# A change to a kernel

A Trainium2 kernel in Tile for eight cores. Each change is traced through the code before it is run; then its result is given, and at the end why.

## The inputs

From the reference program:

~~~python
kernel_name = 'mk_decoder_postln_d1_seqx_r4_aee5e3'
~~~

The reference program's inputs, by name, type and shape, before any split over the cores:

~~~text
x: bfloat16 [8, 256, 256]
ctx_1024: bfloat16 [8, 256, 256]
L0_attn_A_log: bfloat16 [256, 16]
L0_attn_W_B: bfloat16 [16, 256]
L0_attn_W_C: bfloat16 [256, 16]
L0_attn_D_skip: bfloat16 [256]
L0_attn_log_dt: bfloat16 [256]
L0_attn_W_in: bfloat16 [512, 256]
L0_attn_b_in: bfloat16 [512]
L0_attn_W_out: bfloat16 [256, 256]
L0_attn_b_out: bfloat16 [256]
L0_attn_ln_g: bfloat16 [256]
L0_attn_ln_b: bfloat16 [256]
L0_xattn_igate_w: bfloat16 [8, 768]
L0_xattn_igate_b: bfloat16 [8]
L0_xattn_fgate_w: bfloat16 [8, 768]
L0_xattn_fgate_b: bfloat16 [8]
L0_xattn_norm_w: bfloat16 [256]
L0_ffn_gate_w: bfloat16 [6, 256]
L0_ffn_gate_b: bfloat16 [6]
L0_ffn_ew1: bfloat16 [6, 256, 256]
L0_ffn_ew2: bfloat16 [6, 256, 256]
L0_ffn_ew3: bfloat16 [6, 256, 256]
L0_ffn_fc1: bfloat16 [256, 256]
L0_ffn_fc2: bfloat16 [256, 256]
L0_ffn_fc3: bfloat16 [256, 256]
~~~

## The kernel

This version passes the check below.

~~~python
import math
import numpy as np
import concourse.bass as bass
import concourse.tile as tile
from concourse import mybir
BF = mybir.dt.bfloat16
FH = mybir.dt.float16
F32 = mybir.dt.float32
ALU = mybir.AluOpType
AF = mybir.ActivationFunctionType
X = mybir.AxisListType.X
def input_shard_spec():
    b = (("core_a", "core_b", "hbm"), None, None)
    return {"x": b, "ctx_1024": b}
def _consts():
    import ml_dtypes
    p = np.arange(128)
    bf = ml_dtypes.bfloat16
    h16 = np.float16
    cat = lambda *a: np.concatenate([np.ascontiguousarray(x).view(np.uint16) for x in a], 1).view(bf)
    idn = (p[:, None] == p[None, :]).astype(np.float32)
    flip = ((p[:, None] // 32 == p[None, :] // 32) & (p[:, None] % 32 + p[None, :] % 32 == 31)).astype(h16)
    tau = np.concatenate([-8.0 * np.arange(32), -1.0 * np.arange(8)])[None, :].repeat(128, 0)
    dm = np.zeros((128, 4, 16))
    for g in range(4):
        dm[p, g, 4 * g + p // 32] = 1.0
    caus = (np.arange(32)[None, :] + p[:, None] % 32 >= 31).astype(h16)
    one = cat(idn.astype(bf), flip, tau.astype(bf), dm.reshape(128, 64).astype(bf), caus)
    up = (np.arange(256)[None, :] >= p[:, None]).astype(h16)
    neg = np.where(p[None, :] >= p[:, None], 0.0, -30000.0).astype(bf)
    hm = (p[:, None] // 32 == np.arange(4)[None, :]).astype(bf)
    two = cat(idn.astype(h16), -idn.astype(h16), up, neg, (2 * idn).astype(bf), hm)
    s8 = np.zeros((72, 1024))
    s8[64:72] = np.repeat(np.eye(8), 128, axis=1)
    s8[0:8] = -s8[64:72]
    s8[32:40] = -s8[64:72]
    s8 = s8.astype(bf)
    return one, two, s8
def kernel(tc, ins, outs):
    nc = tc.nc
    V, S, P, T = nc.vector, nc.scalar, nc.gpsimd, nc.tensor
    I = {k.replace("L0_", ""): v for k, v in ins.items()}
    out = outs[0]
    scratch = nc.dram_tensor("toep_scratch", [32 + 16 * 256], FH)
    c1, c2, c3 = _consts()
    c1d, c2d, c3d = (nc.inline_tensor(c, f"kconst{i}") for i, c in enumerate((c1, c2, c3)))
    with tc.sbuf_pool(name="cst", bufs=1) as cp, tc.sbuf_pool(name="wrk", bufs=1) as wp, tc.sbuf_pool(
        name="rot", bufs=3
    ) as rp, tc.psum_pool(name="ps", bufs=5) as pp, tc.psum_pool(name="pf", bufs=2) as pf, tc.psum_pool(name="pj", bufs=1) as pj:
        def sb(shape, dt, name):
            return wp.tile(shape, dt, name=name)
        def ps(shape, dt, name):
            return pp.tile(shape, dt, name=name, tag="ps")
        def ps2(shape, dt, name):
            return pf.tile(shape, dt, name=name, tag="pf")
        with tc.manual_schedule():
            o_sb = body(nc, tc, I, scratch, (c1d, c2d, c3d), cp, sb, rp, ps, ps2, pj)
        every = cp.tile([128, 8, 512], BF, name="every")
        mine = o_sb[:].rearrange("p c d -> p (c d)")
        with tc.collective(replica_groups=[list(range(8))], shared_outs=[every[:]], sems=1) as cc:
            (recv,) = cc.sems
            cc.remote_dma_broadcast_einops(every[:], mine, remote_sem=recv, repeat="R p f -> S p R f")
            cc.wait_inc(recv, 16, acquire=[every[:]])
        nc.sync.dma_start(
            out=out[:, :, :].rearrange("r (c p) d -> p r c d", p=128),
            in_=every[:].rearrange("p r (c d) -> p r c d", c=2),
        )
def body(nc, tc, I, scratch, cdram, cp, sb, rp, ps, ps2, pj):
    V, S, P, T = nc.vector, nc.scalar, nc.gpsimd, nc.tensor
    Q, A = nc.sync, nc.scalar
    def load(q, name, shape, src, dt=BF):
        t = cp.tile(shape, dt, name=name)
        q.dma_start(out=t[:], in_=src)
        return t
    def load_t(name, src):
        t = cp.tile([128, src.shape[1] // 128, src.shape[0]], BF, name=name)
        Q.dma_start_transpose(out=t[:], in_=src)
        return t
    tokv = lambda a: a[0, :, :].rearrange("(c p) d -> p c d", p=128)
    mat = lambda a: a[:, :].rearrange("(c p) d -> p c d", p=128)
    S.preload_act_table_set("natural_log_exp_and_others")
    alog = load(Q, "alog", [128, 2, 16], I["attn_A_log"][:, :].rearrange("(c p) s -> p c s", p=128))
    ldt = load(Q, "ldt", [128, 2], I["attn_log_dt"][:].rearrange("(c p) -> p c", p=128))
    x_sb = load(Q, "x_sb", [128, 2, 256], tokv(I["x"]))
    cst = load(Q, "cst", [128, 392], cdram[0][:, :])
    vec = cp.tile([5, 256], BF, name="vec")
    for i, n in enumerate(["attn_ln_g", "attn_ln_b", "attn_D_skip"]):
        P.dma_start(out=vec[i : i + 1, :], in_=I[n][:].unsqueeze(0))
    P.dma_start(out=vec[3:5, :], in_=I["attn_b_in"][:].rearrange("(r d) -> r d", r=2))
    winT = load_t("winT", I["attn_W_in"][:, :])
    wb = load(Q, "wb", [16, 256], I["attn_W_B"][:, :])
    cst2 = load(Q, "cst2", [128, 772], cdram[1][:, :])
    zpad = cp.tile([1, 32], FH, name="zpad")
    V.memset(zpad[:], 0.0)
    Q.dma_start(out=scratch[0:32].unsqueeze(0), in_=zpad[:])
    ctx = load(Q, "ctx", [128, 2, 256], tokv(I["ctx_1024"]))
    wc = load(Q, "wc", [128, 2, 16], I["attn_W_C"][:, :].rearrange("(c p) s -> p c s", p=128))
    order = [6, 0, 1, 2, 3, 4, 5]
    wS = [cp.tile([128, 2, 256], BF, name=f"wS{k}") for k in range(3)]
    wE = [cp.tile([128, 2, 1536], BF, name=f"wE{k}") for k in range(3)]
    def wT(e, k, dc, lo, n):
        return wS[k][:, dc, lo : lo + n] if e == 6 else wE[k][:, dc, 256 * e + lo : 256 * e + lo + n]
    idb = cst[:, 0:128]
    flp = cst[:, 128:256].bitcast(FH)
    tau = cst[:, 256:296]
    dmask = cst[:, 296:360].rearrange("p (g s) -> p g s", g=4)
    caus = cst[:, 360:392].bitcast(FH)
    idh = cst2[:, 0:128].bitcast(FH)
    idn = cst2[:, 128:256].bitcast(FH)
    upw = cst2[:, 256:512].bitcast(FH)
    neg = cst2[:, 512:640]
    two = cst2[:, 640:768]
    hmask = cst2[:, 768:772]
    def cpy(e, o, i):
        if e is S:
            S.copy(out=o, in_=i)
        else:
            e.tensor_copy(out=o, in_=i)
    jk = cp.tile([128, 512], BF, name="jk")
    V.memset(jk[:], 0.0)
    def ps3(shape, dt, name):
        return pj.tile(shape, dt, name=name, tag="pj")
    def warm(n):
        jp = ps3([128, 512], F32, "jp")
        for _ in range(n):
            T.matmul(jp[:], jk[:, 0:128], jk[:], start=True, stop=True)
    def ln_rs(mv, name):
        rs = sb([128, 2], F32, name + "_rs")
        S.activation(out=rs[:], in_=mv[:, :, 1], func=AF.Ln, bias=eps5[:])
        S.activation(out=rs[:], in_=rs[:], func=AF.Exp, scale=-0.5)
        return rs
    def ln_stat(mv, c, src, name):
        st = sb([128, 6], F32, f"{name}{c}_st")
        V.bn_stats(out=st[:], in_=src)
        return lambda: V.bn_aggr(out=mv[:, c, :], in_=st[:])
    def ln_stats(mv, srcs, name):
        for f in [ln_stat(mv, c, s, name) for c, s in enumerate(srcs)]:
            f()
    def ln_apply(o, src, mv, rs, c):
        V.tensor_scalar(out=o, in0=src, scalar1=mv[:, c, 0:1], scalar2=rs[:, c : c + 1], op0=ALU.subtract, op1=ALU.mult)
    eps5 = cp.tile([128, 1], F32, name="eps5")
    V.memset(eps5[:], 1e-5)
    ones16 = cp.tile([128, 16], F32, name="ones16")
    V.memset(ones16[:], 1.0 / 256)
    big = cp.tile([72, 256], BF, name="big")
    V.memset(big[:], 3e38)
    lg8 = cp.tile([128, 2, 8], F32, name="lg8")
    V.memset(lg8[:], -1e30)
    lnb = sb([128, 1], F32, "lnb")
    V.memset(lnb[:], 0.5 * math.log(32.0))
    ngs = cp.tile([128, 256], BF, name="ngs")
    V.memset(ngs[:], 0.0)
    V.memset(ngs[64:72, :], 1.0)
    sel = cp.tile([128, 8, 128], BF, name="sel")
    V.memset(sel[64:128], 0.0)
    nm = sb([128, 256], BF, "nm")
    V.memset(nm[:], 0.0)
    xmT = sb([128, 256], FH, "xmT")
    V.memset(xmT[:], 0.0)
    wcT = sb([128, 256], BF, "wcT")
    V.memset(wcT[:], 0.0)
    geT = sb([128, 2, 128], BF, "geT")
    V.memset(geT[:], 0.0)
    rt = [cp.tile([128, 4, 128], BF, name=f"rt{k}") for k in range(4)]
    avg = cp.tile([128, 128], BF, name="avg")
    V.memset(avg[:], 1.0 / 128)
    vaug = sb([128, 2, 8, 65], FH, "vaug")
    V.memset(vaug[:, :, :, 32], 1.0)
    onesb = cp.tile([128, 128], BF, name="onesb")
    V.memset(onesb[:], 1.0)
    warm(9)
    mv0 = sb([128, 2, 2], F32, "ln0_mv")
    lac = sb([128, 2, 17], F32, "lac")
    ela = sb([128, 2, 17], F32, "ela")
    earg = sb([128, 2, 16, 40], F32, "earg")
    pta = sb([128, 2, 16, 32], FH, "pta")
    ptb = sb([128, 2, 16, 8], FH, "ptb")
    V.tensor_scalar(out=lac[:, :, 16], in0=ldt[:], scalar1=math.log(1e-4), scalar2=0.0, op0=ALU.max, op1=ALU.min)
    V.scalar_tensor_tensor(out=lac[:, :, 0:16], in0=alog[:], scalar=30.0, in1=lac[:, :, 16:17].to_broadcast([128, 2, 16]), op0=ALU.min, op1=ALU.add)
    S.activation(out=ela[:], in_=lac[:], func=AF.Exp)
    V.tensor_scalar(out=ela[:, :, 0:16], in0=ela[:, :, 0:16], scalar1=-math.log(1e-8), scalar2=1e-8, op0=ALU.min, op1=ALU.max)
    for c in range(2):
        (V, P)[c].tensor_tensor(
            out=earg[:, c],
            in0=ela[:, c, 0:16].unsqueeze(2).to_broadcast([128, 16, 40]),
            in1=tau.unsqueeze(1).to_broadcast([128, 16, 40]),
            op=ALU.mult,
        )
    ln_stats(mv0, [x_sb[:, 0, :], x_sb[:, 1, :]], "ln0")
    S.activation(out=pta[:, 0], in_=earg[:, 0, :, 0:32], func=AF.Exp)
    S.activation(out=ptb[:, 0], in_=earg[:, 0, :, 32:40], func=AF.Exp)
    S.activation(out=pta[:, 1], in_=earg[:, 1, :, 0:32], func=AF.Exp)
    S.activation(out=ptb[:, 1], in_=earg[:, 1, :, 32:40], func=AF.Exp)
    wps = ps([128, 2, 16], BF, "wps")
    for c in range(2):
        T.transpose(wps[:, c, :], wb[:, c * 128 : c * 128 + 128], idb[0:16, 0:16])
    wbT = sb([128, 2, 16], BF, "wbT")
    V.tensor_copy(out=wbT[:], in_=wps[:])
    aps_ = ps([128, 4, 4, 8], F32, "aps")
    for c in range(2):
        for g in range(4):
            T.matmul(aps_[:, g], pta[:, c, 4 * g : 4 * g + 4, :], ptb[:, c, 4 * g : 4 * g + 4, :], start=c == 0 and g == 0, stop=c == 1, skip_group_check=True)
    a_sb = sb([128, 4, 8], FH, "a_sb")
    for s in range(4):
        r = slice(32 * s, 32 * s + 32)
        V.tensor_scalar(out=a_sb[r], in0=aps_[r, :, s, :], scalar1=1.0 / 256, scalar2=None, op0=ALU.mult)
    Q.dma_start(out=bass.AP(scratch, 32, [[8, 128], [1024, 4], [1, 8]]), in_=a_sb[:])
    ctxT = load_t("ctxT", I["ctx_1024"][0, :, :])
    gw = cp.tile([16, 768], BF, name="gw")
    Q.dma_start(out=gw[0:8, :], in_=I["xattn_igate_w"][:, :])
    Q.dma_start(out=gw[8:16, :], in_=I["xattn_fgate_w"][:, :])
    toep = cp.tile([128, 4, 256], FH, name="toep")
    for s in range(4):
        Q.dma_start(out=toep[32 * s : 32 * s + 32], in_=bass.AP(scratch, 256 * s + 1, [[1, 32], [1024, 4], [1, 256]]))
    woutT = load_t("woutT", I["attn_W_out"][:, :])
    wout = load(Q, "wout", [128, 2, 256], mat(I["attn_W_out"]))
    xT = load_t("xT", I["x"][0, :, :])
    mgw = load(Q, "mgw", [6, 256], I["ffn_gate_w"][:, :])
    mgb = load(Q, "mgb", [128, 6], I["ffn_gate_b"][:].partition_broadcast(128))
    for k in range(3):
        Q.dma_start_transpose(out=wS[k][:], in_=I[f"ffn_fc{k + 1}"][:, :])
    for k in range(3):
        Q.dma_start_transpose(out=wE[k][:], in_=I[f"ffn_ew{(1, 3, 2)[k]}"][:, :, :].rearrange("e i d -> (e i) d"))
    vps = ps([128, 2, 6], BF, "vps")
    for c in range(2):
        T.transpose(vps[:, c, 0:5], vec[:, c * 128 : c * 128 + 128], idb[0:5, 0:5])
    vc = sb([128, 2, 5], F32, "vcols")
    V.tensor_copy(out=vc[:], in_=vps[:, :, 0:5])
    LG, LB, DSK, BI0, BI1 = range(5)
    rs0 = ln_rs(mv0, "ln0")
    xh = sb([128, 2, 256], FH, "xh")
    for c in range(2):
        ln_apply(xh[:, c, :], x_sb[:, c, :], mv0, rs0, c)
    vec2 = load(P, "vec2", [128, 2], I["attn_b_out"][:].rearrange("(c p) -> p c", p=128))
    xps = ps([128, 2, 256], FH, "xps")
    for c in range(2):
        for dc in range(2):
            T.transpose(xps[:, dc, c * 128 : c * 128 + 128], xh[:, c, dc * 128 : dc * 128 + 128], flp)
    xnT = sb([128, 2, 256], FH, "xnT")
    for dc in range(2):
        V.tensor_scalar(out=xnT[:, dc, :], in0=xps[:, dc, :], scalar1=vc[:, dc, LG : LG + 1], scalar2=vc[:, dc, LB : LB + 1], op0=ALU.mult, op1=ALU.add)
    xpT = sb([128, 2, 256], FH, "xpT")
    zT = sb([128, 2, 256], FH, "zT")
    xpr = sb([128, 2, 8, 4, 32], FH, "xpr")
    def proj(m):
        q = ps([128, 2, 256], F32, f"xz{m}")
        for ec in range(2):
            for dc in range(2):
                T.matmul(q[:, ec, :], winT[:, dc, 256 * m + ec * 128 : 256 * m + ec * 128 + 128], xnT[:, dc, :], start=dc == 0, stop=dc == 1)
        return q
    q = proj(0)
    b = vc[:, :, BI0 : BI0 + 1]
    V.tensor_scalar(out=xpT[:, 0, :], in0=q[:, 0, :], scalar1=b[:, 0], scalar2=None, op0=ALU.add)
    S.activation(out=xpT[:, 1, :], in_=q[:, 1, :], func=AF.Identity, bias=b[:, 1])
    S.preload_act_table_set("silu_and_others")
    for dc in range(2):
        V.tensor_copy(out=xpr[:, dc], in_=xpT[:, dc, :].rearrange("p (j t) -> p j t", j=8).unsqueeze(2).to_broadcast([128, 8, 4, 32]))
    mis = ps([128, 384], BF, "mis")
    for c in range(2):
        T.transpose(mis[0:16, c * 128 : c * 128 + 128], wc[:, c, :], idb)
    gwT = sb([128, 6, 16], BF, "gwT")
    warm(1)
    bps = ps([128, 8, 16], F32, "bps")
    for j in range(8):
        for dc in range(2):
            T.matmul(bps[:, j, :], xpr[:, dc, j], wbT[:, dc, :], start=dc == 0, stop=dc == 1)
    q = proj(1)
    bm = sb([128, 8, 4, 16], FH, "bm")
    for k in range(2):
        js = slice(4 * k, 4 * k + 4)
        V.tensor_tensor(
            out=bm[:, js], in0=bps[:, js, :].unsqueeze(2).to_broadcast([128, 4, 4, 16]),
            in1=dmask.unsqueeze(1).to_broadcast([128, 4, 4, 16]), op=ALU.mult)
    V.tensor_tensor(out=toep[:, :, 0:32], in0=toep[:, :, 0:32], in1=caus.unsqueeze(1).to_broadcast([128, 4, 32]), op=ALU.mult)
    for ec in range(2):
        S.activation(out=zT[:, ec, :], in_=q[:, ec, :], func=AF.Silu, bias=vc[:, ec, BI1 : BI1 + 1])
    S.preload_act_table_set("natural_log_exp_and_others")
    hp = ps([128, 2, 256], F32, "hp")
    dtm = sb([16, 1], F32, "dtm")
    vsum = sb([128, 2, 8], F32, "vsum")
    V.tensor_reduce(out=vsum[:], in_=ctx[:].rearrange("p c (h e) -> p c h e", h=8), axis=X, op=ALU.add)
    V.tensor_scalar(out=vsum[:], in0=vsum[:], scalar1=1.0 / 32, scalar2=None, op0=ALU.mult)
    dd = sb([128, 2, 128], FH, "dd")
    for c in range(2):
        P.tensor_scalar(out=dd[:, c, :], in0=idh, scalar1=vc[:, c, DSK : DSK + 1], scalar2=None, op0=ALU.mult)
    bout = load(P, "bout", [128, 256], I["attn_b_out"][:].partition_broadcast(128))
    nw = load(P, "nw", [128, 256], I["xattn_norm_w"][:].partition_broadcast(128))
    gbias = cp.tile([128, 16], BF, name="gbias")
    P.dma_start(out=gbias[:, 0:8], in_=I["xattn_igate_b"][:].partition_broadcast(128))
    P.dma_start(out=gbias[:, 8:16], in_=I["xattn_fgate_b"][:].partition_broadcast(128))
    P.dma_start(out=sel[0:72].rearrange("p h t -> p (h t)"), in_=cdram[2][:, :])
    kTm = sb([128, 2, 4, 256], BF, "kTm")
    for dc in range(2):
        P.tensor_tensor(
            out=kTm[:, dc],
            in0=ctxT[:, dc, :].unsqueeze(1).to_broadcast([128, 4, 256]),
            in1=hmask.unsqueeze(2).to_broadcast([128, 4, 256]),
            op=ALU.mult,
        )
    for c in range(2):
        T.matmul(hp[:, c, :], two, x_sb[:, c, :], start=c == 0, stop=False, skip_group_check=True)
        T.matmul(hp[:, c, :], avg[:], bout[:], start=False, stop=False, skip_group_check=True)
    for k in range(6):
        T.transpose(mis[:, 256 + 16 * k : 272 + 16 * k], gw[:, k * 128 : k * 128 + 128], idb[0:16, 0:16])
    xm = ps([16, 256], F32, "xm")
    for j in range(8):
        w = 256 - 32 * j
        for g in range(4):
            T.matmul(xm[:, 32 * j : 256], bm[:, j, g, :], toep[:, g, 0:w], start=j == 0 and g == 0, stop=j == 7 and g == 3, skip_group_check=True)
    V.tensor_copy(out=wcT[0:16, :], in_=mis[0:16, 0:256])
    V.tensor_copy(out=gwT[:], in_=mis[:, 256:352].rearrange("p (k g) -> p k g", k=6))
    gwT2 = sb([128, 2, 16], BF, "gwT2")
    V.tensor_scalar(out=gwT2[:], in0=gwT[:, 0:2, :], scalar1=2.0, scalar2=None, op0=ALU.mult)
    dps = ps([16, 1], F32, "dps")
    for c in range(2):
        T.matmul(dps[:], ones16[:], ela[:, c, 16:17], start=c == 0, stop=c == 1)
    V.tensor_copy(out=dtm[:], in_=dps[:])
    for c in range(2):
        P.tensor_tensor(
            out=vaug[:, c, :, 0:32],
            in0=ctx[:, c, :].rearrange("p (h e) -> p h e", h=8),
            in1=vsum[:, c, :].unsqueeze(2).to_broadcast([128, 8, 32]),
            op=ALU.subtract,
        )
    for c in range(2):
        P.tensor_tensor(out=vaug[:, c, :, 33:65], in0=vaug[:, c, :, 0:32], in1=nw[:].rearrange("p (h e) -> p h e", h=8), op=ALU.mult)
    for k in range(4):
        P.tensor_copy(out=rt[k][0:64], in_=sel[0:64, 4 * (k % 2) : 4 * (k % 2) + 4, :])
        P.memset(rt[k][64:128], 0.0)
    yp = ps([128, 2, 256], F32, "yp")
    hg = ps([128, 2, 16], F32, "hg")
    gxp = ps([128, 5, 16], F32, "gxp")
    gx = sb([128, 2, 16], FH, "gx")
    sw_g = sb([128, 16], F32, "sw_g")
    cg = sb([128, 2, 16], F32, "cg")
    rev = lambda a: a.rearrange("p (c t) -> p c t", c=8)[:, :, ::-1]
    fwd = lambda a: a.rearrange("p (c t) -> p c t", c=8)
    V.tensor_scalar(out=rev(xmT[0:16, :]), in0=fwd(xm[:]), scalar1=dtm[:, 0:1], scalar2=None, op0=ALU.mult)
    for dc in range(2):
        T.matmul(yp[:, dc, :], dd[:, dc, :], xpT[:, dc, :], start=dc == 0, stop=False, skip_group_check=True)
    for dc in range(2):
        T.matmul(yp[:, dc, :], wcT[:, dc * 128 : dc * 128 + 128], xmT[:], start=False, stop=True, skip_group_check=True)
    yz = sb([128, 2, 256], FH, "yz")
    for dc in range(2):
        V.tensor_tensor(out=rev(yz[:, dc, :]), in0=fwd(yp[:, dc, :]), in1=fwd(zT[:, dc, :]), op=ALU.mult)
    x1h = sb([128, 2, 256], FH, "x1h")
    mv1 = sb([128, 2, 2], F32, "ln1_mv")
    for dc in range(2):
        for c in range(2):
            T.matmul(hp[:, c, :], yz[:, dc, c * 128 : c * 128 + 128], woutT[:, dc, :], start=False, stop=dc == 1, skip_group_check=True)
    ln_stats(mv1, [hp[:, 0, :], hp[:, 1, :]], "ln1")
    rs1 = ln_rs(mv1, "ln1")
    for ec in range(2):
        for oc in range(2):
            T.matmul(gxp[:, ec, :], wout[:, oc, ec * 128 : ec * 128 + 128], gwT[:, oc, :], start=oc == 0, stop=oc == 1)
    for oc in range(2):
        T.matmul(gxp[:, 2, :], onesb[:], gwT[:, oc, :], start=oc == 0, stop=oc == 1)
    for c in range(2):
        for k in range(4):
            T.matmul(gxp[:, 3 + c, :], ctxT[:, k % 2, c * 128 : c * 128 + 128], gwT[:, 2 + k, :], start=k == 0, stop=k == 3)
    V.tensor_copy(out=gx[:], in_=gxp[:, 0:2, :])
    V.tensor_copy(out=sw_g[:], in_=gxp[:, 2, :])
    V.tensor_tensor(out=cg[:], in0=gxp[:, 3:5, :], in1=gbias[:].unsqueeze(1).to_broadcast([128, 2, 16]), op=ALU.add)
    for c in range(2):
        for dc in range(2):
            T.matmul(hg[:, c, :], xT[:, dc, c * 128 : c * 128 + 128], gwT2[:, dc, :], start=c == 0 and dc == 0, stop=False, skip_group_check=True)
            T.matmul(hg[:, c, :], vec2[:, dc : dc + 1].to_broadcast([128, 128]), gwT[:, dc, :], start=False, stop=False, skip_group_check=True)
    for dc in range(2):
        for c in range(2):
            T.matmul(hg[:, c, :], yz[:, dc, c * 128 : c * 128 + 128], gx[:, dc, :], start=False, stop=dc == 1, skip_group_check=True)
    warm(4)
    nb1 = sb([128, 2], F32, "nb1")
    V.scalar_tensor_tensor(out=nb1[:], in0=mv1[:, :, 0], scalar=-1.0, in1=rs1[:], op0=ALU.mult, op1=ALU.mult)
    ga = sb([128, 2, 16], F32, "ga")
    gu = sb([128, 2, 16], F32, "gu")
    for c in range(2):
        V.scalar_tensor_tensor(out=gu[:, c, :], in0=sw_g[:], scalar=nb1[:, c : c + 1], in1=cg[:, c, :], op0=ALU.mult, op1=ALU.add)
    for c in range(2):
        V.scalar_tensor_tensor(out=ga[:, c, :], in0=hg[:, c, :], scalar=rs1[:, c : c + 1], in1=gu[:, c, :], op0=ALU.mult, op1=ALU.add)
    S.activation(out=x1h[:, 1, :], in_=hp[:, 1, :], func=AF.Identity, scale=rs1[:, 1:2], bias=nb1[:, 1:2])
    fa = sb([128, 2, 8], F32, "fa")
    V.scalar_tensor_tensor(out=fa[:], in0=ga[:, :, 8:16], scalar=-1.0, in1=ga[:, :, 8:16], op0=ALU.mult, op1=ALU.max)
    i16 = sb([128, 2, 8], FH, "i16")
    V.tensor_copy(out=i16[:], in_=ga[:, :, 0:8])
    ln_apply(x1h[:, 0, :], hp[:, 0, :], mv1, rs1, 0)
    S.activation(out=fa[:], in_=fa[:], func=AF.Exp, scale=-1.0)
    S.activation(out=fa[:], in_=fa[:], func=AF.Ln, bias=1.0)
    lf = sb([128, 2, 8], FH, "lf")
    V.scalar_tensor_tensor(out=lf[:], in0=ga[:, :, 8:16], scalar=0.0, in1=fa[:], op0=ALU.min, op1=ALU.subtract)
    gtps = [ps([72, 256], F32, "gtp0"), ps([8, 256], F32, "gtp1")]
    for gtp in (gtps[0][64:72, :], gtps[1][:]):
        T.matmul(gtp[:, 0:128], i16[:, 0, :], idn, start=True, stop=False, skip_group_check=True)
        T.matmul(gtp[:, 128:256], i16[:, 1, :], idn, start=False, stop=False, skip_group_check=True)
    qT = sb([128, 2, 256], FH, "qT")
    qps = [ps2([128, 256], FH, f"qps{dc}") for dc in range(2)]
    for c in (1, 0):
        for dc in range(2):
            T.transpose(qps[dc][:, c * 128 : c * 128 + 128], x1h[:, c, dc * 128 : dc * 128 + 128], idh)
    for gtp in (gtps[0][64:72, :], gtps[1][:]):
        T.matmul(gtp[:, 0:256], lf[:, 0, :], upw, start=False, stop=False, skip_group_check=True)
        T.matmul(gtp[:, 128:256], lf[:, 1, :], upw[:, 0:128], start=False, stop=True, skip_group_check=True)
    S.copy(out=ngs[0:8, :], in_=gtps[1][:])
    S.copy(out=qT[:, 0, :], in_=qps[0][:])
    S.copy(out=qT[:, 1, :], in_=qps[1][:])
    def scan(k):
        ts = slice(128 * k, 128 * k + 128)
        V.tensor_tensor_scan(out=nm[64:72, ts], data0=gtps[0][64:72, ts], data1=big[64:72, ts], initial=nm[64:72, 127:128] if k else 3e38, op0=ALU.min, op1=ALU.min)
    def blocks(k, e):
        for half in range(2):
            e.tensor_tensor(
                out=rt[2 * k + half][64:72], in0=nm[64:72, 128 * k : 128 * k + 128].unsqueeze(1).to_broadcast([8, 4, 128]),
                in1=sel[64:72, 4 * half : 4 * half + 4, :], op=ALU.mult)
    def low(k):
        ts = slice(128 * k, 128 * k + 128)
        V.tensor_tensor(out=ngs[32:40, ts], in0=gtps[1][:, ts], in1=ngs[0:8, ts], op=ALU.subtract)
    scan(0)
    low(0)
    blocks(0, V)
    scan(1)
    low(1)
    blocks(1, P)
    UN = [(0, 0, 0), (4, 0, 0), (0, 0, 1), (0, 1, 1), (4, 0, 1), (4, 1, 1)]
    kps, dps_, Cs = {}, {}, {}
    def pre(u, pool=None):
        h0, jc, tc_ = UN[u]
        kp = kps[u] = (pool or ps)([128, 4, 128], F32, f"kp{u}")
        for i in range(4):
            h = h0 + i
            T.matmul(kp[:, i, :], kTm[:, h // 4, h % 4, jc * 128 : jc * 128 + 128], qT[:, h // 4, tc_ * 128 : tc_ * 128 + 128], start=True, stop=True)
    def mask(u):
        h0, jc, tc_ = UN[u]
        dps_[u] = ps([128, 4, 128], F32, f"dp{u}")
        if jc == tc_:
            T.matmul(dps_[u][:], idb, neg.unsqueeze(1).to_broadcast([128, 4, 128]), start=True, stop=False, skip_group_check=True)
    def main(u):
        h0, jc, tc_ = UN[u]
        T.matmul(dps_[u][:], ngs[:, jc * 128 : jc * 128 + 128], rt[2 * tc_ + h0 // 4][:], start=jc != tc_, stop=True, skip_group_check=True)
    def fin(u, e=V):
        D = rp.tile([128, 4, 128], FH, name="D", tag="D")
        S.activation(out=D[:], in_=dps_[u][:], func=AF.Exp)
        C = Cs[u] = sb([128, 4, 128], FH, f"C{u}")
        e.tensor_tensor(out=C[:], in0=kps[u][:], in1=D[:], op=ALU.mult)
    def evac(u):
        k = sb([128, 4, 128], F32, f"ks{u}")
        S.copy(out=k[:], in_=kps[u][:])
        kps[u] = k
    fq = ps3([128, 2, 8], F32, "fq")
    T.matmul(fq[:, 0, :], upw[:, 0:128], lf[:, 0, :], start=True, stop=True)
    T.matmul(fq[:, 1, :], upw[:, 0:128], lf[:, 1, :], start=True, stop=False)
    T.matmul(fq[:, 1, :], upw[:, 128:256], lf[:, 0, :], start=False, stop=True)
    fcum = sb([128, 2, 8], F32, "fcum")
    S.copy(out=fcum[:], in_=fq[:])
    mask(0)
    mask(1)
    pre(0)
    warm(1)
    main(0)
    pre(1, ps2)
    main(1)
    fin(0)
    mnp = ps2([128, 2, 128], BF, "mnp")
    for c in range(2):
        T.transpose(mnp[:, c, :], nm[:, c * 128 : c * 128 + 128], idb)
    nfl = sb([128, 2, 8], F32, "nfl")
    V.tensor_tensor(out=nfl[:], in0=mnp[:, :, 64:72], in1=fcum[:], op=ALU.subtract)
    pre(2)
    mask(2)
    main(2)
    fin(1)
    S.activation(out=nfl[:], in_=nfl[:], func=AF.Exp, bias=lnb[:])
    eps_n = 1e-6 * math.sqrt(32.0)
    x2h = sb([128, 2, 256], FH, "x2h")
    mv2 = sb([128, 2, 2], F32, "ln2_mv")
    rs2 = sb([128, 2], F32, "ln2_rs")
    hT, na, co_, hw_ = {}, {}, {}, {}
    def hmm(c, half, pool):
        H = hT[c, half] = pool([128, 4, 65], F32, f"hT{c}{half}")
        for i in range(4):
            h = half * 4 + i
            if c == 0:
                T.matmul(H[:, i, :], Cs[half][:, i, :], vaug[:, 0, h, :], start=True, stop=True)
            else:
                T.matmul(H[:, i, :], Cs[2 + 2 * half][:, i, :], vaug[:, 0, h, :], start=True, stop=False)
                T.matmul(H[:, i, :], Cs[3 + 2 * half][:, i, :], vaug[:, 1, h, :], start=False, stop=True)
    def n1(c, half):
        if half == 0:
            na[c] = sb([128, 8], F32, f"na{c}"), sb([128, 8, 32], F32, f"sq{c}"), sb([128, 8], F32, f"ssq{c}")
        a, sq, ssq = na[c]
        H = hT[c, half]
        hs = slice(4 * half, 4 * half + 4)
        S.activation(out=sq[:, hs, :], in_=H[:, :, 0:32], func=AF.Square)
    def n1b(c, half):
        a, sq, ssq = na[c]
        H = hT[c, half]
        hs = slice(4 * half, 4 * half + 4)
        V.tensor_tensor(out=a[:, hs], in0=H[:, :, 32], in1=nfl[:, c, hs], op=ALU.max)
        V.scalar_tensor_tensor(out=a[:, hs], in0=H[:, :, 32], scalar=-1.0, in1=a[:, hs], op0=ALU.mult, op1=ALU.max)
    def n1c(c, half):
        a, sq, ssq = na[c]
        hs = slice(4 * half, 4 * half + 4)
        V.tensor_reduce(out=ssq[:, hs], in_=sq[:, hs, :], axis=X, op=ALU.add)
    def n2a(c):
        a, sq, ssq = na[c]
        P.tensor_scalar(out=a[:], in0=a[:], scalar1=eps_n, scalar2=None, op0=ALU.add)
        P.tensor_tensor(out=a[:], in0=a[:], in1=a[:], op=ALU.mult)
    def n2b(c):
        a, sq, ssq = na[c]
        co = co_[c] = sb([128, 8], F32, f"co{c}")
        V.scalar_tensor_tensor(out=co[:], in0=a[:], scalar=32e-5, in1=ssq[:], op0=ALU.mult, op1=ALU.add)
        S.activation(out=co[:], in_=co[:], func=AF.Ln, scale=1.0 / 32)
        S.activation(out=co[:], in_=co[:], func=AF.Exp, scale=-0.5)
    def n3a(c):
        hw = hw_[c] = sb([128, 8, 32], F32, f"hw{c}")
        for half in range(2):
            hs = slice(4 * half, 4 * half + 4)
            V.tensor_tensor(out=hw[:, hs, :], in0=hT[c, half][:, :, 33:65], in1=co_[c][:, hs].unsqueeze(2).to_broadcast([128, 4, 32]), op=ALU.mult)
    def n3b(c):
        hw = hw_[c]
        V.tensor_tensor(out=hw[:], in0=hw[:], in1=x1h[:, c, :].rearrange("p (h e) -> p h e", h=8), op=ALU.add)
    def n3c(c):
        return ln_stat(mv2, c, hw_[c][:].rearrange("p h e -> p (h e)"), "ln2")
    def n4a(c):
        S.activation(out=rs2[:, c : c + 1], in_=mv2[:, c, 1:2], func=AF.Ln, bias=eps5[:])
        S.activation(out=rs2[:, c : c + 1], in_=rs2[:, c : c + 1], func=AF.Exp, scale=-0.5)
    def n4b(c):
        ln_apply(x2h[:, c, :], hw_[c][:].rearrange("p h e -> p (h e)"), mv2, rs2, c)
    x2T = sb([128, 2, 2, 128], FH, "x2T")
    ge = sb([128, 2, 6], BF, "ge")
    gbc = sb([128, 2, 6, 128], BF, "gbc")
    sg = sb([128, 2, 6], F32, "sg")
    sr = sb([128, 2, 6], F32, "sr")
    st = sb([128, 2, 6], F32, "st")
    top = sb([128, 2, 8], F32, "top")
    mk = sb([128, 2, 6], F32, "mk")
    sw = sb([128, 2], F32, "sw")
    lps_ = {}
    def x2t(c, e):
        xp = ps([128, 2, 128], FH, f"x2p{c}")
        for dc in range(2):
            T.transpose(xp[:, dc, :], x2h[:, c, dc * 128 : dc * 128 + 128], idh)
        cpy(e, x2T[:, c], xp[:])
    def logits(c):
        lps = ps2([128, 6], F32, f"lps{c}")
        for dc in range(2):
            T.matmul(lps[:], x2T[:, c, dc, :], mgT[:, dc, :], start=dc == 0, stop=dc == 1)
        V.tensor_tensor(out=lg8[:, c, 0:6], in0=lps[:], in1=mgb[:], op=ALU.add)
    def router1(c):
        l = lg8[:, c, 0:6]
        if c == 0:
            V.tensor_scalar(out=sg[:, c], in0=l, scalar1=-80.0, scalar2=-1.0, op0=ALU.max, op1=ALU.mult)
            S.activation(out=sg[:, c], in_=sg[:, c], func=AF.Exp)
            V.max(out=top[:, c, :], in_=lg8[:, c, :])
            V.tensor_scalar(out=mk[:, c], in0=l, scalar1=top[:, c, 1:2], scalar2=None, op0=ALU.is_ge)
        else:
            S.activation(out=st[:, c], in_=l, func=AF.Tanh, scale=0.5)
            S.activation(out=sg[:, c], in_=l, func=AF.Silu)
            V.max(out=top[:, c, :], in_=lg8[:, c, :])
            V.tensor_scalar(out=sr[:, c], in0=l, scalar1=-1.0, scalar2=None, op0=ALU.min)
            V.tensor_scalar(out=mk[:, c], in0=l, scalar1=top[:, c, 1:2], scalar2=None, op0=ALU.is_ge)
            V.reciprocal(out=sr[:, c], in_=sr[:, c])
    def router1b(c):
        if c == 0:
            V.tensor_scalar(out=sg[:, c], in0=sg[:, c], scalar1=1.0, scalar2=None, op0=ALU.add)
            yield
            V.reciprocal(out=sg[:, c], in_=sg[:, c])
        else:
            V.tensor_scalar(out=st[:, c], in0=st[:, c], scalar1=0.5, scalar2=0.5, op0=ALU.mult, op1=ALU.add)
            V.tensor_tensor(out=sg[:, c], in0=sg[:, c], in1=sr[:, c], op=ALU.mult)
            yield
            V.tensor_tensor(out=sg[:, c], in0=sg[:, c], in1=st[:, c], op=ALU.max)
        yield
        V.tensor_tensor(out=mk[:, c], in0=mk[:, c], in1=sg[:, c], op=ALU.mult)
        yield
        V.tensor_reduce(out=sw[:, c : c + 1], in_=mk[:, c], axis=X, op=ALU.add)
        yield
        V.tensor_scalar(out=sw[:, c : c + 1], in0=sw[:, c : c + 1], scalar1=1e-8, scalar2=None, op0=ALU.add)
        yield
        V.reciprocal(out=sw[:, c : c + 1], in_=sw[:, c : c + 1])
        yield
        V.tensor_scalar(out=ge[:, c], in0=mk[:, c], scalar1=sw[:, c : c + 1], scalar2=None, op0=ALU.mult)
    def router2(c):
        geps = ps2([6, 128], BF, f"geps{c}")
        T.transpose(geps[:], ge[:, c, :], idb)
        V.tensor_scalar(out=geT[0:6, c, :], in0=geps[:], scalar1=-1.0, scalar2=None, op0=ALU.mult)
        for k in range(2):
            es = range(4 * k, min(4 * k + 4, 6))
            gb = ps2([128, len(es), 128], F32, f"gb{c}{k}")
            for i, e in enumerate(es):
                T.matmul(gb[:, i, :], sel[:, e, :], geT[:, c, :], start=True, stop=True)
            S.copy(out=gbc[:, c, 4 * k : 4 * k + len(es), :], in_=gb[:])
    yo, hh, hms = {}, {}, {}
    def up(c, n):
        e = order[n]
        h = hh[c, n] = ps([128, 2, 2, 128], F32, f"h_{c}_{e}")
        for k in range(2):
            for ic in range(2):
                for dc in range(2):
                    T.matmul(h[:, k, ic, :], wT(e, k, dc, ic * 128, 128), x2T[:, c, dc, :], start=dc == 0, stop=dc == 1)
    def act(c, n):
        e = order[n]
        sl = rp.tile([128, 2, 128], BF, name="sl", tag="sl")
        S.activation(out=sl[:], in_=hh[c, n][:, 0], func=AF.Silu)
        hm = hms[c, n] = rp.tile([128, 2, 128], BF, name="hm", tag="hm")
        if e < 6:
            sg_ = rp.tile([128, 2, 128], BF, name="sg_", tag="sg_")
            (V if n >= 5 and c else P).tensor_tensor(out=sg_[:], in0=sl[:], in1=gbc[:, c, e, :].unsqueeze(1).to_broadcast([128, 2, 128]), op=ALU.mult)
            sl = sg_
        V.tensor_tensor(out=hm[:], in0=sl[:], in1=hh[c, n][:, 1], op=ALU.mult)
    def down(c, n):
        e = order[n]
        if n == 0:
            yo[c] = ps2([128, 256], F32, f"yo{c}")
            T.matmul(yo[c][:], idh, x2h[:, c, :], start=True, stop=False)
        for ic in range(2):
            T.matmul(yo[c][:], hms[c, n][:, ic, :], wT(e, 2, ic, 0, 256), start=False, stop=n == 6 and ic == 1)
    o_sb = sb([128, 2, 256], BF, "o_sb")
    mv3 = sb([128, 2, 2], F32, "ln3_mv")
    rs3 = sb([128, 2], F32, "ln3_rs")
    I32 = mybir.dt.int32
    nv = sb([128, 1], F32, "nv")
    ny = sb([128, 1], F32, "ny")
    nt = sb([128, 1], F32, "nt")
    def newton():
        V.tensor_scalar(out=nv[:], in0=mv3[:, 0, 1:2], scalar1=1e-5, scalar2=None, op0=ALU.add)
        yield
        V.tensor_scalar(out=nt[:].bitcast(I32), in0=nv[:].bitcast(I32), scalar1=1, scalar2=None, op0=ALU.arith_shift_right)
        yield
        V.tensor_scalar(out=ny[:].bitcast(I32), in0=nt[:].bitcast(I32), scalar1=-1, scalar2=0x5F3759DF, op0=ALU.mult, op1=ALU.add)
        for _ in range(3):
            yield
            V.scalar_tensor_tensor(out=nt[:], in0=ny[:], scalar=nv[:], in1=ny[:], op0=ALU.mult, op1=ALU.mult)
            yield
            V.tensor_scalar(out=nt[:], in0=nt[:], scalar1=-0.5, scalar2=1.5, op0=ALU.mult, op1=ALU.add)
            yield
            V.tensor_tensor(out=ny[:], in0=ny[:], in1=nt[:], op=ALU.mult)
        yield
        V.tensor_scalar(out=o_sb[:, 0, :], in0=yo[0][:], scalar1=mv3[:, 0, 0:1], scalar2=ny[:], op0=ALU.subtract, op1=ALU.mult)
    def out_(c):
        ln_stat(mv3, c, yo[c][:], "ln3")()
        S.preload_act_table_set("natural_log_exp_and_others")
        S.activation(out=rs3[:, c : c + 1], in_=mv3[:, c, 1:2], func=AF.Ln, bias=eps5[:])
        S.activation(out=rs3[:, c : c + 1], in_=rs3[:, c : c + 1], func=AF.Exp, scale=-0.5)
        ln_apply(o_sb[:, c, :], yo[c][:], mv3, rs3, c)
    def step(g, n=1):
        for _ in range(n):
            next(g, None)
    hmm(0, 0, ps2)
    pre(3)
    mask(3)
    main(3)
    fin(2)
    hmm(0, 1, ps2)
    n1(0, 0)
    n1b(0, 0)
    n1(0, 1)
    fin(3)
    n1b(0, 1)
    n1c(0, 0)
    n1c(0, 1)
    n2a(0)
    pre(4)
    mask(4)
    main(4)
    fin(4)
    n2b(0)
    pre(5)
    mask(5)
    main(5)
    hmm(1, 0, ps)
    warm(1)
    fin(5)
    n3a(0)
    n3b(0)
    n1(1, 0)
    f = n3c(0)
    n1b(1, 0)
    f()
    n4a(0)
    n1c(1, 0)
    hmm(1, 1, ps)
    mps = ps2([128, 2, 6], BF, "mps")
    for c in range(2):
        T.transpose(mps[:, c, :], mgw[:, c * 128 : c * 128 + 128], idb[0:6, 0:6])
    mgT = sb([128, 2, 6], BF, "mgT")
    S.copy(out=mgT[:], in_=mps[:])
    n1(1, 1)
    n4b(0)
    n1b(1, 1)
    n1c(1, 1)
    n2a(1)
    x2t(0, S)
    logits(0)
    n2b(1)
    router1(0)
    r0 = router1b(0)
    up(0, 0)
    step(r0)
    n3a(1)
    step(r0)
    n3b(1)
    step(r0)
    f = n3c(1)
    step(r0)
    f()
    step(r0)
    n4a(1)
    S.preload_act_table_set("silu_and_others")
    step(r0)
    n4b(1)
    step(r0, 5)
    up(0, 1)
    x2t(1, V)
    router2(0)
    up(0, 2)
    logits(1)
    act(0, 0)
    up(0, 3)
    seq = [(c, n) for c in range(2) for n in range(7)]
    LA = 4
    r1 = None
    nw_ = None
    for k, (c, n) in enumerate(seq):
        if k:
            act(c, n)
        if k == 1:
            router1(1)
            r1 = router1b(1)
        if r1:
            step(r1, 3)
        if nw_:
            step(nw_, 3)
        if k + LA < 14:
            up(*seq[k + LA])
        down(c, n)
        if k == 4:
            router2(1)
        if k == 6:
            ln_stat(mv3, 0, yo[0][:], "ln3")()
            nw_ = newton()
    step(nw_, 20)
    out_(1)
    return o_sb
~~~

## The check

Each version is built for the chip and then run in the instruction-level simulator with its race detector on. The run must end, and the outputs must be finite and agree with the reference within bounds. A version can fail by a data race, a semaphore race, a deadlock, NaN or inf, wrong values, a read of memory that it has not written, or a refusal by the build. The simulator fills memory that was never written with NaN and refuses most reads of bytes that still belong to an earlier tile. Tile gives a tile its slot at its first write; tiles of one tag take their slots in the order in which the code first writes them, while other ready work may be reordered; a deadlock over slots is found when the kernel is built.

## Change 1, to the kernel above

~~~diff
--- before.py
+++ after.py
@@ -40,7 +40,6 @@
     nc = tc.nc
     V, S, P, T = nc.vector, nc.scalar, nc.gpsimd, nc.tensor
     I = {k.replace("L0_", ""): v for k, v in ins.items()}
-    out = outs[0]
     scratch = nc.dram_tensor("toep_scratch", [32 + 16 * 256], FH)
     c1, c2, c3 = _consts()
     c1d, c2d, c3d = (nc.inline_tensor(c, f"kconst{i}") for i, c in enumerate((c1, c2, c3)))
@@ -54,18 +53,8 @@
         def ps2(shape, dt, name):
             return pf.tile(shape, dt, name=name, tag="pf")
         with tc.manual_schedule():
-            o_sb = body(nc, tc, I, scratch, (c1d, c2d, c3d), cp, sb, rp, ps, ps2, pj)
-        every = cp.tile([128, 8, 512], BF, name="every")
-        mine = o_sb[:].rearrange("p c d -> p (c d)")
-        with tc.collective(replica_groups=[list(range(8))], shared_outs=[every[:]], sems=1) as cc:
-            (recv,) = cc.sems
-            cc.remote_dma_broadcast_einops(every[:], mine, remote_sem=recv, repeat="R p f -> S p R f")
-            cc.wait_inc(recv, 16, acquire=[every[:]])
-        nc.sync.dma_start(
-            out=out[:, :, :].rearrange("r (c p) d -> p r c d", p=128),
-            in_=every[:].rearrange("p r (c d) -> p r c d", c=2),
-        )
-def body(nc, tc, I, scratch, cdram, cp, sb, rp, ps, ps2, pj):
+            body(nc, tc, I, scratch, (c1d, c2d, c3d), cp, sb, rp, ps, ps2, pj, outs[0])
+def body(nc, tc, I, scratch, cdram, cp, sb, rp, ps, ps2, pj, out):
     V, S, P, T = nc.vector, nc.scalar, nc.gpsimd, nc.tensor
     Q, A = nc.sync, nc.scalar
     def load(q, name, shape, src, dt=BF):
@@ -159,8 +148,6 @@
     V.memset(xmT[:], 0.0)
     wcT = sb([128, 256], BF, "wcT")
     V.memset(wcT[:], 0.0)
-    geT = sb([128, 2, 128], BF, "geT")
-    V.memset(geT[:], 0.0)
     rt = [cp.tile([128, 4, 128], BF, name=f"rt{k}") for k in range(4)]
     avg = cp.tile([128, 128], BF, name="avg")
     V.memset(avg[:], 1.0 / 128)
@@ -405,8 +392,8 @@
     def scan(k):
         ts = slice(128 * k, 128 * k + 128)
         V.tensor_tensor_scan(out=nm[64:72, ts], data0=gtps[0][64:72, ts], data1=big[64:72, ts], initial=nm[64:72, 127:128] if k else 3e38, op0=ALU.min, op1=ALU.min)
-    def blocks(k, e):
-        for half in range(2):
+    def blocks(k, es):
+        for half, e in enumerate(es):
             e.tensor_tensor(
                 out=rt[2 * k + half][64:72], in0=nm[64:72, 128 * k : 128 * k + 128].unsqueeze(1).to_broadcast([8, 4, 128]),
                 in1=sel[64:72, 4 * half : 4 * half + 4, :], op=ALU.mult)
@@ -415,10 +402,10 @@
         V.tensor_tensor(out=ngs[32:40, ts], in0=gtps[1][:, ts], in1=ngs[0:8, ts], op=ALU.subtract)
     scan(0)
     low(0)
-    blocks(0, V)
+    blocks(0, (V, V))
     scan(1)
     low(1)
-    blocks(1, P)
+    blocks(1, (V, P))
     UN = [(0, 0, 0), (4, 0, 0), (0, 0, 1), (0, 1, 1), (4, 0, 1), (4, 1, 1)]
     kps, dps_, Cs = {}, {}, {}
     def pre(u, pool=None):
@@ -535,7 +522,7 @@
     sw = sb([128, 2], F32, "sw")
     lps_ = {}
     def x2t(c, e):
-        xp = ps([128, 2, 128], FH, f"x2p{c}")
+        xp = ps3([128, 2, 128], FH, f"x2p{c}")
         for dc in range(2):
             T.transpose(xp[:, dc, :], x2h[:, c, dc * 128 : dc * 128 + 128], idh)
         cpy(e, x2T[:, c], xp[:])
@@ -579,14 +566,11 @@
         yield
         V.tensor_scalar(out=ge[:, c], in0=mk[:, c], scalar1=sw[:, c : c + 1], scalar2=None, op0=ALU.mult)
     def router2(c):
-        geps = ps2([6, 128], BF, f"geps{c}")
-        T.transpose(geps[:], ge[:, c, :], idb)
-        V.tensor_scalar(out=geT[0:6, c, :], in0=geps[:], scalar1=-1.0, scalar2=None, op0=ALU.mult)
         for k in range(2):
             es = range(4 * k, min(4 * k + 4, 6))
-            gb = ps2([128, len(es), 128], F32, f"gb{c}{k}")
+            gb = (ps2, ps3)[k]([128, len(es), 128], F32, f"gb{c}{k}")
             for i, e in enumerate(es):
-                T.matmul(gb[:, i, :], sel[:, e, :], geT[:, c, :], start=True, stop=True)
+                T.matmul(gb[:, i, :], ge[:, c, e : e + 1].to_broadcast([128, 128]), idb, start=i == 0, stop=i == len(es) - 1, skip_group_check=True)
             S.copy(out=gbc[:, c, 4 * k : 4 * k + len(es), :], in_=gb[:])
     yo, hh, hms = {}, {}, {}
     def up(c, n):
@@ -613,16 +597,14 @@
             T.matmul(yo[c][:], idh, x2h[:, c, :], start=True, stop=False)
         for ic in range(2):
             T.matmul(yo[c][:], hms[c, n][:, ic, :], wT(e, 2, ic, 0, 256), start=False, stop=n == 6 and ic == 1)
-    o_sb = sb([128, 2, 256], BF, "o_sb")
+    o_sb = [sb([128, 256], BF, f"o_sb{c}") for c in range(2)]
     mv3 = sb([128, 2, 2], F32, "ln3_mv")
     rs3 = sb([128, 2], F32, "ln3_rs")
     I32 = mybir.dt.int32
-    nv = sb([128, 1], F32, "nv")
-    ny = sb([128, 1], F32, "ny")
-    nt = sb([128, 1], F32, "nt")
-    def newton():
-        V.tensor_scalar(out=nv[:], in0=mv3[:, 0, 1:2], scalar1=1e-5, scalar2=None, op0=ALU.add)
-        yield
+    def newton(var, name):
+        nv, ny, nt = (sb([128, 1], F32, name + k) for k in "vyt")
+        V.tensor_scalar(out=nv[:], in0=var, scalar1=1e-5, scalar2=None, op0=ALU.add)
+        yield ny
         V.tensor_scalar(out=nt[:].bitcast(I32), in0=nv[:].bitcast(I32), scalar1=1, scalar2=None, op0=ALU.arith_shift_right)
         yield
         V.tensor_scalar(out=ny[:].bitcast(I32), in0=nt[:].bitcast(I32), scalar1=-1, scalar2=0x5F3759DF, op0=ALU.mult, op1=ALU.add)
@@ -633,14 +615,12 @@
             V.tensor_scalar(out=nt[:], in0=nt[:], scalar1=-0.5, scalar2=1.5, op0=ALU.mult, op1=ALU.add)
             yield
             V.tensor_tensor(out=ny[:], in0=ny[:], in1=nt[:], op=ALU.mult)
-        yield
-        V.tensor_scalar(out=o_sb[:, 0, :], in0=yo[0][:], scalar1=mv3[:, 0, 0:1], scalar2=ny[:], op0=ALU.subtract, op1=ALU.mult)
     def out_(c):
         ln_stat(mv3, c, yo[c][:], "ln3")()
         S.preload_act_table_set("natural_log_exp_and_others")
         S.activation(out=rs3[:, c : c + 1], in_=mv3[:, c, 1:2], func=AF.Ln, bias=eps5[:])
         S.activation(out=rs3[:, c : c + 1], in_=rs3[:, c : c + 1], func=AF.Exp, scale=-0.5)
-        ln_apply(o_sb[:, c, :], yo[c][:], mv3, rs3, c)
+        ln_apply(o_sb[c][:], yo[c][:], mv3, rs3, c)
     def step(g, n=1):
         for _ in range(n):
             next(g, None)
@@ -649,52 +629,54 @@
     mask(3)
     main(3)
     fin(2)
+    n1(0, 0)
     hmm(0, 1, ps2)
-    n1(0, 0)
+    pre(4)
+    mask(4)
     n1b(0, 0)
     n1(0, 1)
     fin(3)
+    main(4)
     n1b(0, 1)
     n1c(0, 0)
     n1c(0, 1)
     n2a(0)
-    pre(4)
-    mask(4)
-    main(4)
-    fin(4)
-    n2b(0)
     pre(5)
     mask(5)
     main(5)
+    fin(4)
+    n2b(0)
+    warm(2)
     hmm(1, 0, ps)
-    warm(1)
     fin(5)
     n3a(0)
+    n1(1, 0)
     n3b(0)
-    n1(1, 0)
+    n1b(1, 0)
     f = n3c(0)
-    n1b(1, 0)
+    n1c(1, 0)
     f()
     n4a(0)
-    n1c(1, 0)
+    warm(2)
     hmm(1, 1, ps)
     mps = ps2([128, 2, 6], BF, "mps")
     for c in range(2):
         T.transpose(mps[:, c, :], mgw[:, c * 128 : c * 128 + 128], idb[0:6, 0:6])
     mgT = sb([128, 2, 6], BF, "mgT")
+    warm(4)
+    n1(1, 1)
     S.copy(out=mgT[:], in_=mps[:])
-    n1(1, 1)
-    n4b(0)
     n1b(1, 1)
     n1c(1, 1)
     n2a(1)
-    x2t(0, S)
+    n4b(0)
+    x2t(0, V)
+    n2b(1)
     logits(0)
-    n2b(1)
     router1(0)
+    S.preload_act_table_set("silu_and_others")
     r0 = router1b(0)
     up(0, 0)
-    step(r0)
     n3a(1)
     step(r0)
     n3b(1)
@@ -703,40 +685,58 @@
     step(r0)
     f()
     step(r0)
-    n4a(1)
-    S.preload_act_table_set("silu_and_others")
+    nw1 = newton(mv2[:, 1, 1:2], "nw1")
+    y1 = next(nw1)
     step(r0)
-    n4b(1)
-    step(r0, 5)
+    step(nw1)
+    step(r0)
+    step(nw1)
+    step(r0)
+    step(nw1, 3)
     up(0, 1)
+    act(0, 0)
+    up(0, 2)
+    router2(0)
+    step(nw1, 20)
+    V.tensor_scalar(out=x2h[:, 1, :], in0=hw_[1][:].rearrange("p h e -> p (h e)"), scalar1=mv2[:, 1, 0:1], scalar2=y1[:], op0=ALU.subtract, op1=ALU.mult)
     x2t(1, V)
-    router2(0)
-    up(0, 2)
+    up(0, 3)
     logits(1)
-    act(0, 0)
-    up(0, 3)
-    seq = [(c, n) for c in range(2) for n in range(7)]
-    LA = 4
-    r1 = None
-    nw_ = None
-    for k, (c, n) in enumerate(seq):
-        if k:
-            act(c, n)
-        if k == 1:
-            router1(1)
-            r1 = router1b(1)
-        if r1:
-            step(r1, 3)
-        if nw_:
-            step(nw_, 3)
-        if k + LA < 14:
-            up(*seq[k + LA])
-        down(c, n)
-        if k == 4:
-            router2(1)
-        if k == 6:
-            ln_stat(mv3, 0, yo[0][:], "ln3")()
-            nw_ = newton()
-    step(nw_, 20)
-    out_(1)
-    return o_sb
+    every = cp.tile([128, 2, 8, 256], BF, name="every")
+    def send(cc, c):
+        cc.remote_dma_broadcast_einops(every[:, c], o_sb[c][:], remote_sem=cc.sems[c], repeat="R p f -> S p R f")
+    def store(cc, c):
+        cc.wait_inc(cc.sems[c], 16, acquire=[every[:, c]])
+        Q.dma_start(out=out[:, 128 * c : 128 * c + 128, :].rearrange("r p d -> p r d"), in_=every[:, c])
+    with tc.collective(replica_groups=[list(range(8))], shared_outs=[every[:, c] for c in range(2)], sems=2) as cc:
+        seq = [(c, n) for c in range(2) for n in range(7)]
+        LA = 4
+        r1 = None
+        nw_ = None
+        for k, (c, n) in enumerate(seq):
+            if k:
+                act(c, n)
+            if k == 1:
+                router1(1)
+                r1 = router1b(1)
+            if r1:
+                step(r1, 3)
+            if nw_:
+                step(nw_, 3)
+            if k + LA < 14:
+                up(*seq[k + LA])
+            down(c, n)
+            if k == 4:
+                router2(1)
+            if k == 6:
+                ln_stat(mv3, 0, yo[0][:], "ln3")()
+                nw_ = newton(mv3[:, 0, 1:2], "nw3")
+                y3 = next(nw_)
+            if k == 11:
+                step(nw_, 20)
+                V.tensor_scalar(out=o_sb[0][:], in0=yo[0][:], scalar1=mv3[:, 0, 0:1], scalar2=y3[:], op0=ALU.subtract, op1=ALU.mult)
+        send(cc, 0)
+        out_(1)
+        send(cc, 1)
+        store(cc, 0)
+        store(cc, 1)
~~~

### Trace

1. Hunks in order.
   - `kernel` passes `outs[0]` into `body`. The closing collective and store move into `body`, inside `manual_schedule`.
   - `geT` and its memset go.
   - `blocks` takes an engine per half: (V, V), then (V, P).
   - `x2p` moves from tag ps to pj (one slot).
   - `router2` drops `geps`, builds `gb` from `ge` and `idb`, and puts k=1 in pj.
   - `o_sb` becomes two [128, 256] tiles.
   - `newton` is generalised and yields `ny`.
   - The attention tail is reordered, with more `warm`.
   - `n4a(1)`/`n4b(1)` become Newton plus a `tensor_scalar`.
   - `every` becomes [128, 2, 8, 256], with two sends, two semaphores and two stores.

2. Does the new `router2` compute the same gate rows? Before, `sel[:, e, :]` had -1 in row e and `geT` held -ge, so the product was +ge. Now lhsT is `ge[:, c, e : e + 1].to_broadcast([128, 128])` and rhs is `idb`: out[m, t] = sum over k of ge[k, e]·I[k, t] = ge[t, e], on all 128 partitions. Both operands are bf16 in SBUF, and a stride-0 stationary operand has the same form as `vec2`. `start=i == 0` clears the bank's bits. Matmuls i=1..3 use disjoint 128-column ranges whose bits are clear, so they overwrite, as the Trainium skill's PSUM page states for a matmul without first_mm. Four times 128 fp32 is 2048 bytes, one bank. The values agree.

3. Does anything still need `geT`, or lose its writer? `geT` was read only by `router2`. `sel` keeps its memset and DMA for `blocks` and the `rt` copies. `rt[3][64:72]` is still written by P after P's memset; `rt[2]` is now written by V after that P memset, and the tile dependency orders the two engines. All of `rt` is written before `main`.

4. Is `ge` complete before `router2(0)`? For c=0 `router1b` runs, per step: add, reciprocal, mk, reduce, add, reciprocal, ge, which is seven steps. The earlier `step(r0)` before `n3a(1)` and the closing `step(r0, 5)` are gone. What remains is one after `n3a(1)`, `n3b(1)`, the `f = n3c(1)` line, `f()` and `y1`, then one after each of two `step(nw1)`: 1, 2, 3, 4, 5, 6, 7. The seventh writes `ge[:, 0]`, exactly enough. For c=1, three steps at each of k=1, 2, 3 give nine, and `router2(1)` comes at k=4.

5. Newton counts. `next` computes `nv` and yields `ny`. Eleven steps remain: shift, magic, three times three. For `nw1`: 1+1+3, then 20, so it is exhausted before `x2h[:, 1, :]` is written. Its input `mv2[:, 1, 1:2]` is written by `f()` just before. For `nw3`: k=7..10 give 12, and k=11 gives 3 and then 20 more, all before `o_sb[0]`. The returned tile is the final `ny`. Names `nw1v`, `nw3v` and so on are distinct. `rs2[:, 1]` has no reader left.

6. Slots of tag ps (5) through the moved units. Live first: gtp0, gtp1, dp0, dp1, kp0. kp2 and dp2 take gtp slots after `scan`/`low`; kp3 and dp3 take those freed by `fin(0)`; kp4 takes dp1, freed by `fin(1)`'s Exp. Unit 4 has jc=0, tc=1, so `mask(4)` writes nothing and dp4 is first written in `main(4)`; `fin(2)` has its inputs by then. kp5 takes the other `fin(2)` slot, and dp5 one from `fin(3)`. hT10 takes the remaining `fin(3)` slot; hT11 follows `fin(4)`. Every releasing op stands earlier on S and V and needs only earlier TensorE work. No cycle.

7. Up tiles: with hT10 and hT11 held, h0, h1, h2 fill ps. `up(0, 3)` needs `n3a(1)` or `act(0, 0)`, both issued earlier. In the loop, h1, h2, h3 are live when h4 comes. `act(0, 0)` runs before `router2(0)`, but order[0] is 6, which skips `gbc`.

8. Tag pf (2): hT00 and hT01 are held to `n3a(0)`, then mps, lps0, gb00, lps1, yo0, gb10, yo1. Could yo1 wait on yo0, whose last read is at k=11? If slots rotated strictly, `down` at k=7 would stall, hm (3 slots) would stop at k=10, and the k=11 read would never come. But Tile allocates from a free pool: gb10 takes lps1's place, the S copy frees it, and yo1 takes that one while yo0 stays. The old code sent geps1, gb10 and gb11 through one slot beside yo0, which fits that reading.

9. Tag pj (1): fq (S copy), jp tiles, x2p0 (V copy), gb01 (S copy), x2p1 (V copy), gb11 (S copy). Each reader precedes the next first write in its own queue and waits on no later TensorE op. `x2t(1, V)`'s transposes wait for `copy` of gb01, whose S predecessors are `act(0, 0)` and gb00's copy. That closes.

10. Tables and tail. S does `n2b(1)` Ln/Exp and `router1(0)` Exp, then the silu preload; later S work is Silu, Tanh and copies until `out_(1)` reloads the Ln/Exp set. `n1` now precedes `n1b` for each half, so `na[c]` exists. `mgT` is copied before `logits(0)`.

11. Collective. `every[:, c]` is [128, 8, 256], 8 slots of 256, and the repeat pattern "S p R f" is kept with f=256. Each send has its own semaphore, so half 1's arrivals cannot satisfy half 0's wait of 16, the hazard the Trainium skill's DMA page gives for in-flight transfers sharing a semaphore. Is 16 still the full count? The old one passed with 16 for one broadcast; each semaphore here also gets one. `store(cc, 0)` follows `wait_inc` with `acquire=[every[:, 0]]`, while half 1 lands in disjoint bytes. `out[:, 128c : 128c+128, :]` as p r d matches [128, 8, 256] in shape, and tokens are chunked (c p) as before. The collective helper's internals are not printed: whether it accepts two slices of one tile, or manual scheduling around it, stays open.

12. Do peers write `every` early, or meet this core's DMA transposes? `every` is fresh and nothing local writes it. Tile serializes transposes against remote sends. Transposes feed weights loaded long before, besides `ctxT` and `xT` from the inputs.

13. Weighing: the gate broadcast, step counts and slot order close. The riskiest new access is the remote write into `every[:, c]`, closed by `cc.wait_inc(cc.sems[c], 16, acquire=[every[:, c]])`. Some doubt remains about the helper inside the manual schedule. The forecast is a pass.

Verdict before the run: it passes the check (chance of passing: 76 in 100).

### Result

The version passed the check.

## Why change 1 passed

A near version failed with a data race:

~~~text
   bass_rust.RaceCondition: Serialization hazard on a cycle of cores: each core sends the next a remote DMA, all can be in flight at once, and on each core one crossbar transpose can be in flight together with the DMA that arrives and the one it sends.
   core 0 > core 1: I-116 (complete once core 1's semaphore $255 >= 10); core 1's transpose I-261 (complete once core 1's semaphore $118 >= 64)
   core 1 > core 0: I-116 (complete once core 0's semaphore $255 >= 12); core 0's transpose I-261 (complete once core 0's semaphore $118 >= 64)
~~~

From that version to this one:

~~~diff
--- before.py
+++ after.py
@@ -54,15 +54,6 @@
             return pf.tile(shape, dt, name=name, tag="pf")
         with tc.manual_schedule():
-            every = cp.tile([128, 2, 8, 256], BF, name="every")
-            with tc.collective(replica_groups=[list(range(8))], shared_outs=[every[:, c] for c in range(2)], sems=2) as cc:
-                def send(c, mine):
-                    cc.remote_dma_broadcast_einops(every[:, c], mine, remote_sem=cc.sems[c], repeat="R p f -> S p R f")
-                def store(c):
-                    cc.wait_inc(cc.sems[c], 16, acquire=[every[:, c]])
-                    nc.sync.dma_start(
-                        out=outs[0][:, 128 * c : 128 * c + 128, :].rearrange("r p d -> p r d"), in_=every[:, c]
-                    )
-                body(nc, tc, I, scratch, (c1d, c2d, c3d), cp, sb, rp, ps, ps2, pj, send, store)
-def body(nc, tc, I, scratch, cdram, cp, sb, rp, ps, ps2, pj, send, store):
+            body(nc, tc, I, scratch, (c1d, c2d, c3d), cp, sb, rp, ps, ps2, pj, outs[0])
+def body(nc, tc, I, scratch, cdram, cp, sb, rp, ps, ps2, pj, out):
     V, S, P, T = nc.vector, nc.scalar, nc.gpsimd, nc.tensor
     Q, A = nc.sync, nc.scalar
@@ -712,33 +703,40 @@
     up(0, 3)
     logits(1)
-    seq = [(c, n) for c in range(2) for n in range(7)]
-    LA = 4
-    r1 = None
-    nw_ = None
-    for k, (c, n) in enumerate(seq):
-        if k:
-            act(c, n)
-        if k == 1:
-            router1(1)
-            r1 = router1b(1)
-        if r1:
-            step(r1, 3)
-        if nw_:
-            step(nw_, 3)
-        if k + LA < 14:
-            up(*seq[k + LA])
-        down(c, n)
-        if k == 4:
-            router2(1)
-        if k == 6:
-            ln_stat(mv3, 0, yo[0][:], "ln3")()
-            nw_ = newton(mv3[:, 0, 1:2], "nw3")
-            y3 = next(nw_)
-        if k == 11:
-            step(nw_, 20)
-            V.tensor_scalar(out=o_sb[0][:], in0=yo[0][:], scalar1=mv3[:, 0, 0:1], scalar2=y3[:], op0=ALU.subtract, op1=ALU.mult)
-    send(0, o_sb[0][:])
-    out_(1)
-    send(1, o_sb[1][:])
-    store(0)
-    store(1)
+    every = cp.tile([128, 2, 8, 256], BF, name="every")
+    def send(cc, c):
+        cc.remote_dma_broadcast_einops(every[:, c], o_sb[c][:], remote_sem=cc.sems[c], repeat="R p f -> S p R f")
+    def store(cc, c):
+        cc.wait_inc(cc.sems[c], 16, acquire=[every[:, c]])
+        Q.dma_start(out=out[:, 128 * c : 128 * c + 128, :].rearrange("r p d -> p r d"), in_=every[:, c])
+    with tc.collective(replica_groups=[list(range(8))], shared_outs=[every[:, c] for c in range(2)], sems=2) as cc:
+        seq = [(c, n) for c in range(2) for n in range(7)]
+        LA = 4
+        r1 = None
+        nw_ = None
+        for k, (c, n) in enumerate(seq):
+            if k:
+                act(c, n)
+            if k == 1:
+                router1(1)
+                r1 = router1b(1)
+            if r1:
+                step(r1, 3)
+            if nw_:
+                step(nw_, 3)
+            if k + LA < 14:
+                up(*seq[k + LA])
+            down(c, n)
+            if k == 4:
+                router2(1)
+            if k == 6:
+                ln_stat(mv3, 0, yo[0][:], "ln3")()
+                nw_ = newton(mv3[:, 0, 1:2], "nw3")
+                y3 = next(nw_)
+            if k == 11:
+                step(nw_, 20)
+                V.tensor_scalar(out=o_sb[0][:], in0=yo[0][:], scalar1=mv3[:, 0, 0:1], scalar2=y3[:], op0=ALU.subtract, op1=ALU.mult)
+        send(cc, 0)
+        out_(1)
+        send(cc, 1)
+        store(cc, 0)
+        store(cc, 1)
~~~

The change could most easily have broken where the sends share a core with its crossbar transposes (`load_t`, the `wS` and `wE` loads). The near version opened `with tc.collective(...)` before calling `body`, so the context was entered ahead of every `Q.dma_start_transpose`. Its run stopped on a cycle: core 0's I-116 and core 1's I-116, each in flight with transpose I-261. In this version `with tc.collective(replica_groups=[list(range(8))], shared_outs=[every[:, c] for c in range(2)], sems=2) as cc:` stands after `logits(1)`, behind all transposes in program order.

The hang-debugging page of the Trainium skill gives the rule: a remote write that only raises a semaphore counts too, and writes that close a cycle of cores while each core transposes can hang the DMA. I-116 is likely traffic from entering the collective, such as a ready signal, since its number is below the transpose's while the data sends come last; the message calls it a remote DMA and does not name its line.

The data itself is guarded by `cc.wait_inc(cc.sems[c], 16, acquire=[every[:, c]])`: eight pushes add 2 each, and the store's read of that half waits for 16.

On a chip. No chip run of this version is shown, and a pass in the simulator leaves that open.

The trace in hindsight. The forecast was right, but the trace's main reason was not the real risk. Step 12 asked about transposes and closed on "Tile serializes transposes against remote sends" and "Transposes feed weights loaded long before". The first is too wide: the near version was built by the same tool and the message shows a remote DMA and a transpose on each of two cores left unordered. What separates the versions is where `with tc.collective` is opened, which the trace did not examine. Step 13 named the remote write into `every[:, c]`, closed by the `acquire=` wait, as the riskiest access; that wait also stands in the near version. Steps 3 to 5 recount correctly: seven `step(r0)` calls, eleven Newton steps after the first. Step 8 rested on free-pool allocation; the pass settles that the build found no deadlock. It also settles step 11's doubt about two slices.

To carry over. When a collective moves in a kernel with crossbar transposes, check where its context is opened against every transpose on each core, signals included, besides checking the receive wait.
